# A change to a kernel

A Trainium2 kernel in raw Bass. Each change is traced through the code before it is run; then its result is given, and at the end why.

## The inputs

From the reference program:

~~~python
kernel_name = 'mk_hybrid_d1_jaxref_r8_52f1ac'
~~~

The reference program's inputs, by name, type and shape:

~~~text
L0_attn_a_x: float32 [1, 2048, 256]
L0_attn_a_Wq: float32 [256, 256]
L0_attn_a_bq: float32 [256]
L0_attn_a_Wk: float32 [64, 256]
L0_attn_a_bk: float32 [64]
L0_attn_a_Wv: float32 [64, 256]
L0_attn_a_bv: float32 [64]
L0_attn_a_Wo: float32 [256, 256]
L0_attn_a_bo: float32 [256]
L0_attn_b_Wq: float32 [256, 256]
L0_attn_b_Wk: float32 [256, 256]
L0_attn_b_Wv: float32 [256, 256]
L0_attn_b_Wo: float32 [256, 256]
L0_ffn_gate_W_packed: int32 [2048, 128]
L0_ffn_gate_scales: float32 [2048, 8]
L0_ffn_up_W_packed: int32 [2048, 128]
L0_ffn_up_scales: float32 [2048, 8]
L0_ffn_down_W_packed: int32 [256, 1024]
L0_ffn_down_scales: float32 [256, 64]
~~~

## The kernel

This version passes the check below. Parts that the changes do not touch are left out, as marked.

~~~python
from contextlib import ExitStack
import numpy as np
import concourse.bass as bass
from concourse import mybir
F32 = mybir.dt.float32
F32R = mybir.dt.float32r
I32 = mybir.dt.int32
BF16 = mybir.dt.bfloat16
ALU = mybir.AluOpType
ACT = mybir.ActivationFunctionType
AX = mybir.AxisListType
P = 128
S = 2048
D = 256
NB = S // P
KC = D // P
TW = 512
NT = S // TW
BT = TW // P
HD = 16
NHEAD = 16
# ... lines 22 to 34 stand in the diff
    phases = 0
    whole = None
    def __init__(self, nc, ctx):
        self.nc, self.ctx = nc, ctx
        Tools.phases += 1
        self.at = Tools.phases
    def sb(self, name, shape, dt=F32):
        return self.ctx.enter_context(self.nc.sbuf_tensor(f"{name}_{self.at}", shape, dt))
    def ps(self, name, shape, dt=F32):
        return self.ctx.enter_context(self.nc.psum_tensor(f"{name}_{self.at}", shape, dt))
    def sem(self, name):
        return Tools.whole.enter_context(self.nc.semaphore(f"{name}_{self.at}"))
ONE = 1
def start_from_one(eng, sems):
    for sem in sems:
        eng.sem_inc(sem, ONE)
def hold(eng, per, sem, value):
    eng.wait_ge(sem, ONE + value)
# ... lines 53 to 58 left out
def setup_phase(nc, io, per):
    with ExitStack() as ctx:
        t = Tools(nc, ctx)
        nat = t.sb("w_natural", [P, 13, D])
        ps = [t.ps(f"wt_ps{i}", [P, KC, P]) for i in range(4)]
        s_w, s_x, s_id, s_t, s_h, s_l, s_m = (t.sem(n) for n in
                                              ("s_w", "s_x", "s_id", "s_t", "s_h", "s_l", "s_m"))
        chunks = per["chunks"]
        block = ctx.enter_context(nc.Block())
        @block.sync
        def _(sp):
            for c, parts in enumerate(chunks):
                for src, row, rows, at in parts:
                    sp.dma_start(nat[at:at + rows, c, :], src[row:row + rows, :]).then_inc(s_w, 16)
            xv = io["x"].rearrange("o (b p) d -> p (o b) d", p=P)
            sp.dma_start(per["x"][:, :, :], xv).then_inc(s_x, 16)
            bq = io["bq"].rearrange("(c p o) -> p c o", p=P, o=1)
            with nc.allow_non_contiguous_dma(reason="a few hundred bias values"):
                sp.dma_start(per["bias"][:, 0:2, 0:1], bq).then_inc(s_x, 16)
                sp.dma_start(per["bias"][0:64, 2, 0:1], io["bk"].rearrange("(p o) -> p o", o=1)).then_inc(s_x, 16)
                for j in range(2):
                    sp.dma_start(per["bias"][j:P:2, 0:2, 1:2], bq[1 - j:P:2, :, :]).then_inc(s_x, 16)
                    sp.dma_start(per["bias"][j:64:2, 2, 1:2],
                                 io["bk"].rearrange("(p o) -> p o", o=1)[1 - j:64:2, :]).then_inc(s_x, 16)
                sp.dma_start(per["sign"][:, :], io["sign"]).then_inc(s_x, 16)
            sp.dma_start(per["bv"][:, :], io["bv"].partition_broadcast(P)).then_inc(s_x, 16)
            sp.dma_start(per["bo"][:, :], io["bo"].partition_broadcast(P)).then_inc(s_x, 16)
            sp.dma_start(per["cos"][:, :], io["cos"]).then_inc(per["s_rope"], 16)
            sp.dma_start(per["sin"][:, :], io["sin"]).then_inc(per["s_rope"], 16)
            for m, w in enumerate(("gate_s", "up_s")):
                sp.dma_start(per["scales"][:, :, 8 * m:8 * (m + 1)], io[w].rearrange("(n p) k -> p n k", p=P)).then_inc(per["s_scales"], 16)
            for h in range(2):
                sp.dma_start(per["scales"][:, :, 16 + 4 * h:20 + 4 * h],
                             io["down_s"][h * P:(h + 1) * P, :].rearrange("p (n k) -> p n k", k=4)).then_inc(per["s_scales"], 16)
# ... lines 93 to 115 stand in the diff
            return w[:, part, :, c * P:(c + 1) * P]
        @block.tensor
        def _(pe):
            pe.wait_ge(s_id, 1)
            pe.wait_ge(s_w, 16 * n_w)
            for c in range(len(chunks)):
                if c >= 4:
                    pe.wait_ge(s_l, c - 3)
                for k in range(KC):
                    last = pe.transpose(ps[c % 4][:, k, :], nat[:, c, k * P:(k + 1) * P], per["ident"][:, :])
                last.then_inc(s_t, 1)
        @block.scalar
        def _(act):
            for c in range(len(chunks)):
                act.wait_ge(s_t, c + 1)
                act.activation(weight(c, 0), ps[c % 4][:, :, :], ACT.Copy).then_inc(s_h, 1)
        @block.vector
        def _(dve):
            for c in range(len(chunks)):
                dve.wait_ge(s_h, c + 1)
                dve.tensor_tensor(weight(c, 1), ps[c % 4][:, :, :], weight(c, 0).bitcast(F32), ALU.subtract).then_inc(s_l, 1)
            dve.wait_ge(s_l, len(chunks))
# ... lines 138 to 144 left out
            dve.wait_ge(s_x, 16 * 10)
            for rows, c in ((P, slice(0, 2)), (64, slice(2, 3))):
                b = per["bias"][0:rows, c, 1]
                dve.tensor_scalar(b, b, per["sign"][0:rows, 0:1], None, ALU.mult)
class Dequant:
    def __init__(self, t, io, per):
        self.io, self.per = io, per
        NI = 3 * P
        self.pk = [t.sb(f"packed{i}", [P, NI], I32) for i in range(2)]
# ... lines 154 to 157 left out
        self.mf = t.sb("magnitude_f", [P, NI * 2])
        self.sf = t.sb("sign_f", [P, NI * 2])
        self.wv = t.sb("w_values", [P, 2 * NI])
        self.wt = t.sb("w_turned", [P, 2 * NI])
        self.st = [t.sb(f"w_parts{i}", [P, 2, WCH], F32R) for i in range(2)]
# ... lines 163 to 175 stand in the diff
        dve.wait_ge(self.s_ld[b], 48 * (j // 2 + 1))
        dve.wait_ge(self.s_wv, j)
        for k in range(2):
            dve.tensor_scalar(self.mg[:, :, k], self.pk[b][:, :], 4 * k, 7, ALU.logical_shift_right, ALU.bitwise_and)
            op = dve.tensor_scalar(self.sg[:, :, k], self.pk[b][:, :], 4 * k + 3, 1, ALU.logical_shift_right, ALU.bitwise_and)
        op.then_inc(self.s_x, 1)
    def over(self, act, j):
        act.wait_ge(self.s_x, j + 1)
        mg = self.mg[:, :, :].rearrange("p n k -> p (n k)")
        act.activation(self.r1[:, :], mg, ACT.Relu, bias=self.per["consts"][:, 0:1])
        act.activation(self.r2[:, :], mg, ACT.Relu, bias=self.per["consts"][:, 1:2], scale=2.0).then_inc(self.s_y, 1)
    def transpose(self, pe, j, out):
        pe.wait_ge(self.s_wv, j + 1)
        for c in range(6):
            last = pe.transpose(out[:, c // 4, (c % 4) * P:(c % 4 + 1) * P], self.wv[:, c * P:(c + 1) * P], self.per["ident"][:, :])
        return last
# ... lines 192 to 198 stand in the diff
        for j in range(NF):
            n, b = j, j % 2
            done = [0]
            def step(op):
                op.then_inc(self.s_c, 1)
                done[0] += 1
                pool.wait_ge(self.s_c, n * CH + done[0])
            pool.wait_ge(self.s_x, n + 1)
            pool.tensor_copy(mf, flat(self.mg)).then_inc(self.s_c, 1)
            done[0] += 1
            step(pool.tensor_scalar(sf, flat(self.sg), -1.0, 0.5, ALU.mult, ALU.add))
            pool.wait_ge(self.s_y, n + 1)
            step(pool.tensor_tensor(r1, r1, r2, ALU.add))
            step(pool.tensor_tensor(mf, mf, r1, ALU.add))
            step(pool.tensor_tensor(mf, mf, sf, ALU.mult))
            sc = self.per["scales"][:, bass.ds(n, 1), :].rearrange("p o s -> p (o s)")
# ... lines 215 to 221 stand in the diff
            pool.wait_ge(self.s_c, (n + 1) * CH)
            pool.tensor_tensor(self.st[b][:, 1, :], self.wt[:, :], self.st[b][:, 0, :].bitcast(F32),
                               ALU.subtract).then_inc(self.s_hl, 1)
            pool.wait_ge(self.s_hl, n + 1)
            pool.dma_start(self.per["w_scr"][bass.ds(n, 1), :, :].rearrange("o p n -> p (o n)"),
                           self.st[b][:, :, :].bitcast(F32).rearrange("p a n -> p (a n)")).then_inc(self.s_st[b], 16)
        for b in range(2):
            pool.wait_ge(self.s_st[b], 16 * NF // 2)
class NormT:
    def __init__(self, nc, t, per, slots):
        self.nc, self.per, self.slots = nc, per, slots
        self.xnt = t.sb("xnt", [P, 2, KC, S], F32R)
        self.xn = t.sb("xn", [P, BT, D])
        self.st = t.sb("ln_stats", [P, NB, 6])
        self.mv = t.sb("ln_meanvar", [P, NB, 2])
        self.sm = t.sb("ln_small", [P, 3, NB])
        self.s_c, self.s_xn, self.s_t, self.s_h, self.s_l = (t.sem(n) for n in ("ln_c", "ln_xn", "ln_t", "ln_h", "ln_l"))
    def stats(self, dve, tile):
        x, st, mv = self.per["x"], self.st, self.mv
        blocks = range(tile * BT, (tile + 1) * BT)
# ... lines 242 to 265 left out
    def norm(self, dve, tile):
        for b in range(BT):
# ... lines 268 to 270 left out
            dve.tensor_scalar(self.xn[:, b, :], self.per["x"][:, blk, :], self.mv[:, blk, 0:1],
                              self.sm[:, 1, blk:blk + 1], ALU.subtract, ALU.mult).then_inc(self.s_xn, 1)
# ... lines 273 to 282 left out
    def high(self, act, blk):
        act.wait_ge(self.s_t, blk + 1)
        act.activation(self.part(0, blk), self.slots[blk % len(self.slots)][:, :, :], ACT.Copy).then_inc(self.s_h, 1)
# ... lines 286 to 293 left out
def project_phase(nc, io, per, layer, heads):
    rope = layer == "a"
    with ExitStack() as ctx:
        t = Tools(nc, ctx)
        ps = [t.ps(f"pj_ps{i}", [P, TW]) for i in range(6)]
# ... lines 299 to 304 left out
        VB = 2
# ... lines 306 to 320 left out
        steps = [(tile, f) for tile in range(NT) for f in range(len(feats))]
        q_scr, k_scr, v_scr = per["q_scr"], per["k_scr"], per["v_scr_" + layer]
        items = []
# ... lines 324 to 338 left out
        def _(pe):
            def main(item, beside):
                beside()
                kind, n = item
                if kind == "v":
# ... lines 344 to 347 left out
                    cols = slice(n * P, (n + 1) * P)
                    for k in range(KC):
                        last = split3(pe, ps[4 + n % 2][:, 0:vn], ln.parts(k, cols),
# ... lines 351 to 354 left out
                _, at, rows, rot, _ = feats[f]
                if f == 0:
                    ln.wait_tile(pe, tile)
                cols = slice(tile * TW, (tile + 1) * TW)
# ... lines 359 to 361 left out
                for out, rotated in ((a, False), (r, True)) if rope else ((a, False),):
                    for k in range(KC):
                        o = rot if rotated else at
                        last = split3(pe, out[0:rows, :], (w(0, k, o, rows, rotated), w(1, k, o, rows, rotated)),
# ... lines 366 to 374 left out
        def _(dve):
# ... lines 376 to 386 left out
            def main(item, beside):
                kind, n = item
                if kind == "v":
# ... lines 390 to 394 left out
                    dst = vst[m % 2][:, n % VB, :, 0:HD]
# ... lines 396 to 402 left out
                _, _, rows, _, fb = feats[f]
                cols = slice(tile * TW, (tile + 1) * TW)
# ... lines 405 to 437 left out
        def _(act):
            def main(item, beside):
# ... lines 440 to 443 left out
                rows = feats[steps[n][1]][2]
# ... lines 445 to 453 left out
                act.activation(hi[b][0:rows, :], src[0:rows, :], ACT.Copy).then_inc(s_hi, 1)
# ... lines 455 to 460 left out
        def load(eng, tile, parts, s_g0=s_g0):
            cols = slice(tile * TW, (tile + 1) * TW)
            eng.wait_ge(heads.s_clr[0], heads.n_clear)
            for b in range(nbuf):
                eng.wait_ge(s_out[b], 48 * len(range(b, (tile + 1) * len(feats), nbuf)))
            if "q" in parts:
                heads.load_q(eng, 0, 0, s_g0, cols)
            if "k" in parts:
                heads.load_k(eng, 0, 0, s_g0, cols)
            if "v" in parts:
                for b in range(2):
                    eng.wait_ge(s_vd[b], 16 * (tile + 1) * (BT // VB // 2))
                heads.load_v(eng, 0, 0, s_g0, slice(tile * BT, (tile + 1) * BT))
        @block.gpsimd
        def _(pool):
            heads.clear(pool, 0)
            for n, (tile, f) in enumerate(steps):
                if rope:
                    rows = feats[f][2]
# ... lines 480 to 484 left out
            if not rope:
                load(pool, NT - 1, "kv")
                pool.wait_ge(s_g0, NT * (heads.n_qk + 16) - 16 * 4)
        @block.sync
        def _(sp):
            for tile in range(NT):
                for kind, n in items[tile]:
                    if rope and tile and (kind, n) == items[tile][2]:
                        load(sp, tile - 1, "qkv", s_g0q)
                    if kind == "v":
# ... lines 495 to 499 left out
                        continue
                    kind, _, rows, _, ft = feats[steps[n][1]]
# ... lines 502 to 504 left out
                    nh = rows // HD
                    scr = q_scr if kind == "q" else k_scr
                    rows3 = (lo, hi, hi) if kind == "q" else (hi, lo, hi)
                    for j, part in enumerate(rows3):
                        sp.dma_start(scr[h0:h0 + nh, j * HD:(j + 1) * HD, tile * TW:(tile + 1) * TW],
                                     part[b][0:rows, :].bitcast(F32)).then_inc(s_out[b], 16)
            load(sp, NT - 1, "qkv" if rope else "q", s_g0q)
# ... lines 512 to 528 stand in the diff
    maxima = tagged(0, GROUP_M[LEAD0:]) + [x for g in range(1, NG) for x in tagged(g, GROUP_M)]
# ... lines 530 to 538 stand in the diff
            cost.append(cost[-1] + COL0 + TW - P * max(0, kb - BT * t))
    late, held, at, done = [], [], 0, m_lead0
    for n, (g, t, kb) in enumerate(steps):
        s = n % (len(steps) // NG) + 1
        if s <= KNEE:
            ahead = m_lead if g else m_lead0
            upto = g * m_all + ahead + (m_all - ahead) * cost[s] / cost[KNEE]
        else:
            upto = (g + 1) * m_all + m_lead * (cost[s] - cost[KNEE]) / (cost[-1] - cost[KNEE])
        other = held
        if extra:
            other = other + [(kind, n // 10) for kind, place in (("X", 0), ("Y", 2), ("T", 6)) if n % 10 == place]
        held, part = [], []
        while at < len(maxima) and (done < upto - 1e-6 or maxima[at][0] == "R"):
# ... lines 553 to 567 left out
    out, wait = [], []
    for x in plan:
        if x[0] == "O":
            wait.append([x, 0])
            continue
        out.append(x)
        if x[0] == "PV" and wait:
# ... lines 575 to 577 left out
    return out + [x for x, _ in wait]
class Heads:
    def __init__(self, t_, per, layer):
        self.per, self.layer = per, layer
# ... lines 582 to 618 stand in the diff
        sp.dma_start(self.vg[u][:, blocks, :], v[:, blocks, bass.ds(g * self.VW, self.VW)]).then_inc(sem, 16)
def attention_phase(nc, io, per, layer, heads):
    shared, NKP = heads.shared, heads.NKP
    qt, kt, vg = ([unit[g % 2] for g in range(NG)] for unit in (heads.qt, heads.kt, heads.vg))
    extra = layer == "a"
# ... lines 624 to 731 stand in the diff
                        pe.wait_ge(s_ot, g * NT + t)
                    w0 = width(t, kb)
                    n = pvs[x] % NPR
                    for h in range(GH):
                        v = vg[g][:, kb, 0:VC] if shared else vg[g][:, kb, h * VC:(h + 1) * VC]
                        last = pe.matmul(ps_o[32 * h:32 * h + VC, w0:TW], v, pr[n][:, h, w0:TW],
                                         start=kb == 0, stop=kb == BT * (t + 1) - 1)
                    last.then_inc(s_pv, 1)
                elif x[0] == "O":
# ... lines 741 to 770 stand in the diff
                    turned = [n + 1 for y, n in ringed.items() if y[0] == "O" and (y[1], y[2]) < (g, t)]
                    act.wait_ge(s_rf, max(turned, default=0))
                    act.activation(ot[:, :], ps_o[:, :], ACT.Copy).then_inc(s_ot, 1)
        @block.gpsimd
# ... lines 775 to 818 stand in the diff
        t = Tools(nc, ctx)
        ps = [t.ps(f"at_ps{i}", [P, KC, P]) for i in range(2)]
        po = [t.ps(f"o_ps{i}", [P, D]) for i in range(2)]
        at = [t.sb(f"att_t{i}", [P, 2, KC, P], F32R) for i in range(2)]
        s_t, s_h, s_l, s_o, s_x, s_b = (t.sem(n) for n in ("s_t", "s_h", "s_l", "s_o", "s_x", "s_b"))
        att, x, wt = per["att"], per["x"], per["wt_" + layer]
        block = ctx.enter_context(nc.Block())
        @block.tensor
        def _(pe):
            def turn(b):
                if b >= 2:
                    pe.wait_ge(s_l, b - 1)
                for k in range(KC):
                    last = pe.transpose(ps[b % 2][:, k, :], att[:, b, k * P:(k + 1) * P], per["ident"][:, :])
                last.then_inc(s_t, 1)
            turn(0)
            for b in range(NB):
# ... lines 836 to 838 left out
                if b >= 2:
                    pe.wait_ge(s_x, b - 1)
                for k in range(KC):
                    a = at[b % 2]
                    last = split3(pe, po[b % 2][:, :], (a[:, 0, k, :], a[:, 1, k, :]),
                                  (wt[:, 0, k, wo:wo + D], wt[:, 1, k, wo:wo + D]), k == 0, k == KC - 1)
                last.then_inc(s_o, 1)
        @block.scalar
        def _(act):
            for b in range(NB):
# ... lines 849 to 851 left out
                act.activation(at[b % 2][:, 0, :, :], ps[b % 2][:, :, :], ACT.Copy).then_inc(s_h, 1)
        def add(dve, b):
# ... lines 854 to 856 left out
            dve.tensor_tensor(x[:, b, :], x[:, b, :], po[b % 2][:, :], ALU.add).then_inc(s_x, 1)
# ... lines 858 to 867 left out
        def _(pool):
            for b in range(NB if layer == "a" else 0):
                pool.tensor_tensor(x[:, b, :], x[:, b, :], per["bo"][:, :], ALU.add).then_inc(s_b, 1)
def mlp_phase(nc, io, per, store):
    LAG = 2
    with ExitStack() as ctx:
# ... lines 874 to 882 left out
        NI = 4
# ... lines 884 to 886 left out
        s_gu, s_sq, s_arg, s_th, s_gl, s_i, s_ih, s_il, s_d, s_dx, s_out = (t.sem(n) for n in (
# ... lines 888 to 892 left out
        def _(sp):
            for n in range(NF):
                sp.dma_start(w[:, n, :, :].bitcast(F32).rearrange("p a n -> p (a n)"), per["w_scr"][n, :, :]).then_inc(s_w[n], 16)
            if store:
# ... lines 897 to 900 left out
                sp.wait_ge(s_out, 16 * NT)
        @block.tensor
        def _(pe):
# ... lines 904 to 907 left out
            def down(i, n):
# ... lines 909 to 911 left out
                for b in range(BT):
                    c = slice(b * P, (b + 1) * P)
                    last = split3(pe, ps_d[:, b, :], (ih[n % NI][:, c], il[n % NI][:, c]),
# ... lines 915 to 917 left out
            def tile(i):
                beside = isinstance(i, int)
                cols = slice(0, TW) if beside else bass.ds(i * TW, TW)
                for n in range(NF):
# ... lines 922 to 927 left out
                    for m, out in enumerate((ps_g[n % 2], ps_u[n % 2])):
                        for k in range(KC):
                            o = (2 * m + k) * P
                            last = split3(pe, out[:, :], (w[:, n, 0, o:o + P], w[:, n, 1, o:o + P]),
# ... lines 932 to 944 left out
        def _(act):
# ... lines 946 to 948 left out
            def tile(i):
                beside = isinstance(i, int)
                def first(n):
                    act.wait_ge(s_gu, ONE + i * NF + (n + 1))
                    if not beside or n >= 2:
                        act.wait_ge(s_th, ONE + i * NF + (n - 1))
                    act.activation(ta[n % 2][:, :], ps_g[n % 2][:, :], ACT.Square, scale=B ** 0.5).then_inc(s_sq, 1)
                def third(i, n):
                    act.wait_ge(s_i, ONE + i * NF + (n + 1))
                    if not beside or n >= NI:
                        act.wait_ge(s_d, ONE + i * NF + (n - NI + 1))
                    act.activation(ih[n % NI][:, :], ti[n % 2][:, :], ACT.Copy).then_inc(s_ih, 1)
                for n in range(NF):
                    first(n)
                    act.wait_ge(s_arg, ONE + i * NF + (n + 1))
                    if not beside or n >= 2:
                        act.wait_ge(s_gl, ONE + i * NF + (n - 1))
                    act.activation(tb[n % 2][:, :], ta[n % 2][:, :], ACT.Tanh, scale=C).then_inc(s_th, 1)
# ... lines 967 to 975 left out
        def _(dve):
# ... lines 977 to 982 left out
            def add(i):
                dve.wait_ge(s_d, ONE + i * NF + NF)
                x = per["x"][:, bass.ds(i * BT, BT), :]
                dve.tensor_tensor(x, x, ps_d[:, :, :], ALU.add).then_inc(s_dx, 1)
            def tile(i):
                beside = isinstance(i, int)
                for n in range(NF):
# ... lines 990 to 992 left out
                    dve.wait_ge(s_sq, ONE + i * NF + (n + 1))
                    dve.scalar_tensor_tensor(out=ta[b][:, :], in0=ta[b][:, :], scalar=1.0, in1=ps_g[b][:, :],
                                             op0=ALU.add, op1=ALU.mult).then_inc(s_arg, 1)
                    if not beside and n == LAG:
                        add(i - 1)
                    dve.wait_ge(s_th, ONE + i * NF + (n + 1))
                    dve.scalar_tensor_tensor(out=tb[b][:, :], in0=tb[b][:, :], scalar=1.0, in1=ps_g[b][:, :],
                                             op0=ALU.add, op1=ALU.mult).then_inc(s_gl, 1)
                    dve.wait_ge(s_gl, ONE + i * NF + (n + 1))
                    if not beside or n >= 2:
                        dve.wait_ge(s_il, ONE + i * NF + (n - 1))
                    dve.scalar_tensor_tensor(out=ti[b][:, :], in0=ps_u[b][:, :], scalar=0.5, in1=tb[b][:, :],
                                             op0=ALU.mult, op1=ALU.mult).then_inc(s_i, 1)
# ... lines 1006 to 1012 left out
        def _(pool):
            start_from_one(pool, [s_il])
            with pool.Fori(0, NT) as i:
                for n in range(NF):
                    pool.wait_ge(s_ih, ONE + i * NF + (n + 1))
                    pool.tensor_tensor(il[n % NI][:, :], ti[n % 2][:, :], ih[n % NI][:, :].bitcast(F32),
                                       ALU.subtract).then_inc(s_il, 1)
def attend(nc, io, per, layer, heads):
    with ExitStack() as ctx:
        per["att"] = Tools(nc, ctx).sb("attended", [P, NB, D])
        attention_phase(nc, io, per, layer, heads)
        output_phase(nc, io, per, layer)
def build(nc, io):
    Tools.phases = 0
    with ExitStack() as ctx:
        Tools.whole = ctx
        t = Tools(nc, ctx)
        per = {
# ... lines 1031 to 1039 stand in the diff
            "v_scr_b": nc.dram_tensor("v_scr_b", (NB, P, NHEAD * VC), F32, kind="Internal").ap(),
            "w_scr": nc.dram_tensor("w_scr", (NF, P, 2 * WCH), F32, kind="Internal").ap(),
            "held": t.sem("s_held"), "s_scales": t.sem("s_scales"), "s_rope": t.sem("s_rope"), "s_w": [t.sem(f"s_w{n}") for n in range(NF)], "nkv_a": NG, "nkv_b": NHEAD,
        }
        per["chunks"] = [
# ... lines 1045 to 1048 left out
        with ExitStack() as first:
            e = Tools(nc, first)
            per.update(wt_a=e.sb("w_t_a", [P, 2, KC, 5 * P], F32R), bo=e.sb("bo", [P, D]),
                       scales=e.sb("scales", [P, NF, 24]), consts=e.sb("consts", [P, 2]))
            heads = Heads(e, per, "a")
# ... lines 1054 to 1061 left out
        with ExitStack() as second:
            heads = Heads(Tools(nc, second), per, "b")
# ... lines 1064 to 1091 left out
~~~

## The check

Each version is built for the chip and then run in the instruction-level simulator with its race detector on. The run must end, and the outputs must be finite and agree with the reference within bounds. A version can fail by a data race, a semaphore race, a deadlock, NaN or inf, wrong values, a read of memory that it has not written, or a refusal by the build. The simulator fills memory that was never written with NaN and refuses most reads of bytes that still belong to an earlier tile. The race detector takes semaphore waits and drains, with what follows from them, as order. Queue order serves between TensorE's matmuls and transposes, except in the row-tile case below; on another engine it does not order a compute instruction's write after an earlier compute instruction's read, whatever the distance. It also counts as data races, when nothing orders them, two engines on one PSUM bank and 32-partition quadrant, reads included; two matmuls from different row tiles of one tiling mode into one bank and quadrant; and two Pool instructions in which different Q7 cores both read or both write the same 16 partitions, the cores being counted from each operand's start partition. A wait on an engine's compute instruction covers its earlier compute instructions. Most reads of SBUF or PSUM bytes last written under another tensor's name are refused, padding included.

## Change 1, to the kernel above

~~~diff
--- before.py
+++ after.py
@@ -22,13 +22,13 @@
 GH = 4
 NG = NHEAD // GH
 QROWS = 3 * HD
-MROW = 2 * QROWS
+HALF = 64
+MASKED = -1.0e30
 F = 2048
 NF = F // P
 BLK = 32
 EPS = 1e-5
 SCALE = HD ** -0.5
-NEG_BIG = -3.0e38
 VC = 32
 WCH = 6 * P
 class Tools:
@@ -93,23 +93,33 @@
             sp.wait_ge(s_x, 16 * 10)
         @block.gpsimd
         def _(pool):
-            ident, mask = per["ident"], per["mask"]
+            ident = per["ident"]
             pool.memset(ident[:, :], 0.0).then_inc(s_m, 1)
-            pool.memset(mask[:, :], 0.0).then_inc(s_m, 1)
             for k, value in enumerate((-4.0, -12.0)):
                 pool.memset(per["consts"][:, k:k + 1], value).then_inc(s_m, 1)
-            pool.memset(per["ident_bf"][:, :], 0.0).then_inc(s_m, 1)
-            pool.memset(per["mask_t"][:, :], 0.0).then_inc(s_m, 1)
-            pool.wait_ge(s_m, 6)
+            pool.memset(per["half_ident"][:, :, :], 0.0).then_inc(s_m, 1)
+            for name, far in (("above", (0, 1)), ("below", (1, 0))):
+                for a in range(2):
+                    for h in range(2):
+                        pool.memset(per[name][:, a, h * HALF:(h + 1) * HALF], MASKED if (a, h) == far else 0.0).then_inc(s_m, 1)
+            pool.wait_ge(s_m, 12)
             pool.affine_select(out=ident[:, :], in_=ident[:, :], compare_op=ALU.not_equal, fill=1.0,
                                base=0, pattern=[[-1, P]], channel_multiplier=1).then_inc(s_id, 1)
-            last = mask[:, TW - P:TW]
-            pool.affine_select(out=last, in_=last, compare_op=ALU.is_ge, fill=NEG_BIG,
-                               base=0, pattern=[[-1, P]], channel_multiplier=1).then_inc(s_id, 1)
-            pool.affine_select(out=per["ident_bf"][:, :], in_=per["ident_bf"][:, :], compare_op=ALU.not_equal, fill=1.0,
-                               base=0, pattern=[[-1, P]], channel_multiplier=1).then_inc(s_id, 1)
-            pool.affine_select(out=per["mask_t"][:, :], in_=per["mask_t"][:, :], compare_op=ALU.is_ge, fill=-1.0e30,
-                               base=0, pattern=[[1, P]], channel_multiplier=-1).then_inc(s_id, 1)
+            for a in range(2):
+                cols = slice(a * HALF, (a + 1) * HALF)
+                for h in range(2):
+                    rows = slice(h * HALF, (h + 1) * HALF)
+                    pool.wait_ge(s_id, 1 + 3 * (2 * a + h))
+                    pool.affine_select(out=per["half_ident"][rows, a, cols], in_=per["half_ident"][rows, a, cols],
+                                       compare_op=ALU.not_equal, fill=1.0,
+                                       base=0, pattern=[[-1, HALF]], channel_multiplier=1).then_inc(s_id, 1)
+                    pool.affine_select(out=per["above"][rows, a, cols], in_=per["above"][rows, a, cols],
+                                       compare_op=ALU.is_ge, fill=MASKED,
+                                       base=0, pattern=[[-1, HALF]], channel_multiplier=1).then_inc(s_id, 1)
+                    pool.affine_select(out=per["below"][rows, a, cols], in_=per["below"][rows, a, cols],
+                                       compare_op=ALU.is_ge, fill=MASKED,
+                                       base=0, pattern=[[1, HALF]], channel_multiplier=-1).then_inc(s_id, 1)
+            pool.wait_ge(s_id, 13)
         n_w = sum(len(parts) for parts in chunks)
         def weight(c, part):
             w, c = (per["wt_a"], c) if c < 5 else (per["wt_b"], c - 5)
@@ -163,13 +173,14 @@
         self.s_ld = [t.sem(f"s_dq_ld{i}") for i in range(2)]
         self.s_st = [t.sem(f"s_dq_st{i}") for i in range(2)]
         self.s_x, self.s_y, self.s_c, self.s_wv, self.s_hl = (t.sem(n) for n in ("s_dq_x", "s_dq_y", "s_dq_c", "s_dq_wv", "s_dq_hl"))
-    def load(self, sp, j):
+    def load(self, act, j):
         n, b, io = j, j % 2, self.io
-        sp.wait_ge(self.s_x, max(j - 1, 0))
+        if j >= 2:
+            act.wait_ge(self.s_x, j - 1)
         for m, w in enumerate(("gate", "up")):
-            sp.dma_start(self.pk[b][:, m * P:(m + 1) * P],
+            act.dma_start(self.pk[b][:, m * P:(m + 1) * P],
                          io[w].rearrange("(n p) k -> n p k", p=P)[bass.ds(n, 1), :, :].rearrange("o p k -> p (o k)")).then_inc(self.s_ld[b], 16)
-        sp.dma_start(self.pk[b][:, 2 * P:3 * P].rearrange("p (h k) -> p h k", h=2),
+        act.dma_start(self.pk[b][:, 2 * P:3 * P].rearrange("p (h k) -> p h k", h=2),
                      io["down"].rearrange("(h p) k -> p h k", p=P)[:, :, bass.ds(n * 64, 64)]).then_inc(self.s_ld[b], 16)
     def unpack(self, dve, j):
         b = j % 2
@@ -192,7 +203,7 @@
     def fetch(self, act, j, src):
         act.wait_ge(self.s_hl, j)
         return act.activation(self.wt[:, :], src.rearrange("p a n -> p (a n)")[:, 0:WCH], ACT.Copy)
-    def values(self, pool, s_e, count):
+    def values(self, pool, s_f, count):
         flat = lambda x: x[:, :, :].rearrange("p n k -> p (n k)")
         r1, r2, mf, sf = self.r1[:, :], self.r2[:, :], self.mf[:, :], self.sf[:, :]
         CH = 6
@@ -215,7 +226,7 @@
             pool.tensor_tensor(self.wv[:, :].rearrange("p (s n) -> p s n", n=BLK),
                                self.mf[:, :].rearrange("p (s n) -> p s n", n=BLK),
                                sc.unsqueeze(2).to_broadcast([P, 24, BLK]), ALU.mult).then_inc(self.s_wv, 1)
-            pool.wait_ge(s_e, count(j))
+            pool.wait_ge(s_f, count(j))
             if j >= 2:
                 pool.wait_ge(self.s_st[b], 16 * (j // 2))
             pool.tensor_copy(self.st[b][:, 0, :], self.wt[:, :]).then_inc(self.s_c, 1)
@@ -512,17 +523,17 @@
             sp.wait_ge(s_g0q, NT * (heads.n_qk + 16) if rope else 16 * 4)
             if rope:
                 sp.wait_ge(per["s_scales"], 16 * 4)
-LEAD = 80
-LEAD0 = 40
+LEAD = 40
+LEAD0 = 20
 KNEE = 22
 COL0 = 80
-GROUP_M = [("M", t, qb, h, c) for t in range(NT) for qb in range(BT) for h in range(GH) for c in range(t + 1)]
+GROUP_M = [("M", t, qb, p, c) for t in range(NT) for qb in range(BT) for p in range(2) for c in range(t + 1)]
 def attention_plan(extra):
     def tagged(g, items):
         out = []
         for x in items:
             out.append(("M", g) + x[1:])
-            if x[2:] == (BT - 1, GH - 1, x[1]):
+            if x[2:] == (BT - 1, 1, x[1]):
                 out.append(("R", g, x[1]))
         return out
     plan = tagged(0, GROUP_M[:LEAD0])
@@ -530,9 +541,9 @@
     steps = [(g, t, kb) for g in range(NG) for t in range(NT) for kb in range(BT * (t + 1))]
     def m_cost(t, qb, c):
         return COL0 + (TW if c < t else (qb + 1) * P)
-    m_all = sum(m_cost(t, qb, c) for _, t, qb, h, c in GROUP_M)
-    m_lead = sum(m_cost(t, qb, c) for _, t, qb, h, c in GROUP_M[:LEAD])
-    m_lead0 = sum(m_cost(t, qb, c) for _, t, qb, h, c in GROUP_M[:LEAD0])
+    m_all = sum(m_cost(t, qb, c) for _, t, qb, p, c in GROUP_M)
+    m_lead = sum(m_cost(t, qb, c) for _, t, qb, p, c in GROUP_M[:LEAD])
+    m_lead0 = sum(m_cost(t, qb, c) for _, t, qb, p, c in GROUP_M[:LEAD0])
     cost = [0]
     for t in range(NT):
         for kb in range(BT * (t + 1)):
@@ -582,37 +593,24 @@
         self.shared = layer == "a"
         self.NKP = 1 if self.shared else 2
         self.qt = [t_.sb(f"qt{u}", [P, 2, S], F32R) for u in range(2)]
-        self.kt = [[[t_.sb(f"kt{u}{p}{h}", [P, S], F32R) for h in range(2)] for p in range(self.NKP)] for u in range(2)]
+        self.kt = [t_.sb(f"kt{u}", [P, self.NKP, S], F32R) for u in range(2)]
         self.VW = VC if self.shared else GH * VC
         self.vg = [t_.sb(f"vg{u}", [P, NB, self.VW]) for u in range(2)]
         self.s_clr = [t_.sem(f"s_clear{u}") for u in range(2)]
-        self.n_clear = 5 * self.NKP + 1
+        self.n_clear = 1
         self.n_qk = 16 * (4 + 2 * self.NKP)
     def clear(self, pool, u):
-        sem = self.s_clr[u]
-        flat = [x for pair in self.kt[u] for x in pair]
-        n = 0
-        for x in [x[:, :] for x in flat] + [self.qt[u][:, :, :]]:
-            pool.memset(x.bitcast(F32), 0.0).then_inc(sem, 1)
-            n += 1
-        pool.wait_ge(sem, n)
-        for k, x in enumerate(flat):
-            pool.memset(x[MROW:MROW + k % 2 + 1, :].bitcast(F32), 1.0).then_inc(sem, 1)
-            n += 1
-        pool.wait_ge(sem, n)
-        for x in flat[1::2]:
-            pool.memset(x[MROW:MROW + 1, :].bitcast(F32), 0.0).then_inc(sem, 1)
-        pool.wait_ge(sem, self.n_clear)
+        pool.memset(self.kt[u][:, :, :].bitcast(F32), 1.0).then_inc(self.s_clr[u], 1)
     def load_q(self, sp, u, g, sem, cols=slice(0, S)):
         for p in range(2):
             for h in range(2):
-                sp.dma_start(self.qt[u][QROWS * h:QROWS * (h + 1), p, cols].bitcast(F32),
+                sp.dma_start(self.qt[u][HALF * h:HALF * h + QROWS, p, cols].bitcast(F32),
                              self.per["q_scr"][bass.ds(g * GH + (2 * p + h), 1), :, cols].rearrange("o r s -> r (o s)")).then_inc(sem, 16)
     def load_k(self, sp, u, g, sem, cols=slice(0, S)):
         for p in range(self.NKP):
             for h in range(2):
                 kh = g * 1 if self.shared else g * GH + (2 * p + h)
-                sp.dma_start(self.kt[u][p][h][QROWS * h:QROWS * (h + 1), cols].bitcast(F32),
+                sp.dma_start(self.kt[u][HALF * h:HALF * h + QROWS, p, cols].bitcast(F32),
                              self.per["k_scr"][bass.ds(kh, 1), :, cols].rearrange("o r s -> r (o s)")).then_inc(sem, 16)
     def load_v(self, sp, u, g, sem, blocks=slice(0, NB)):
         v = self.per["v_scr_" + self.layer].rearrange("b p n -> p b n")
@@ -624,108 +622,119 @@
     with ExitStack() as ctx:
         t_ = Tools(nc, ctx)
         NPR = 3
+        NSB = 3
         pr = [t_.sb(f"probs{i}", [P, GH, TW]) for i in range(NPR)]
-        junk = [t_.sb(f"masked{i}", [P, TW]) for i in range(3)]
         mp = [t_.sb(f"chunk_max{i}", [P, BT, GH, NT]) for i in range(2)]
         neg = [t_.sb(f"neg_max{i}", [P, BT, GH]) for i in range(2)]
+        row = [t_.sb(f"max_row{i}", [2, 2, TW], F32R) for i in range(2)]
         ot = t_.sb("o_t", [P, TW])
         rc = [t_.sb(f"recip{i}", [P, BT * GH]) for i in range(2)]
         dq = Dequant(t_, io, per) if extra else None
-        ps_s = [t_.ps(f"ps_s{p}", [P, 2, TW]) for p in range(2)]
-        ring = [t_.ps(f"ring{i}", [P, TW]) for i in range(3)]
+        ring = [t_.ps(f"ring{i}", [P, 2, TW]) for i in range(2)]
+        ps_s = [t_.ps(f"ps_s{i}", [P, TW]) for i in range(NSB)]
         ps_o = t_.ps("ps_o", [P, TW])
         s_qk = [t_.sem(f"s_qk{u}") for u in range(2)]
         s_vg = [t_.sem(f"s_vg{u}") for u in range(2)]
-        s_rf, s_rd, s_neg, s_s, s_e, s_pv, s_ot, s_rc = (t_.sem(n) for n in (
-            "s_ring_full", "s_ring_done", "s_neg", "s_scores", "s_exp", "s_pv", "s_ot", "s_recip"))
+        s_rf, s_rd, s_ra, s_row, s_neg, s_s, s_e, s_pv, s_ot, s_rc = (t_.sem(n) for n in (
+            "s_ring_full", "s_ring_done", "s_ring_done_act", "s_max_row", "s_neg", "s_scores", "s_exp", "s_pv", "s_ot", "s_recip"))
         plan = attention_plan(extra)
-        def places(kinds, steps):
-            return {x: n for n, x in enumerate([x for x in steps if x[0] in kinds])}
-        ringed, scored, pvs = places("MO", plan), places("SRT", plan), places(("PV",), plan)
-        block_of = {x: n // 2 for x, n in places("S", plan).items()}
-        def slot(x):
-            return x[4] if x[0] == "S" else 0
-        def last_user(x):
-            return max([n + 1 for y, n in scored.items() if n < scored[x] and slot(y) == slot(x)], default=0)
-        def last_row(x):
-            rows = [y for y in scored if y[0] == "R"]
-            j = rows.index(x)
-            return scored[rows[j - 2]] + 1 if j >= 2 else 0
+        def places(kinds):
+            return {x: n for n, x in enumerate([x for x in plan if x[0] in kinds])}
+        ringed, rows, pvs, blocks = places("MORT"), places("R"), places(("PV",)), places("S")
+        by_dve, by_act = places("MO"), places("RT")
+        def scored(g, t, kb, h):
+            return 2 * blocks[("S", g, t, kb, h // 2)] + h % 2
+        half = [slice(HALF * h, HALF * (h + 1)) for h in range(2)]
+        plain = [slice(HALF * h, HALF * h + QROWS) for h in range(2)]
+        shifted = [slice(HALF * h, HALF * h + QROWS + 1) for h in range(2)]
+        ident, above, below = per["half_ident"], per["above"], per["below"]
         block = ctx.enter_context(nc.Block())
         def width(t, kb):
             return P * max(0, kb - BT * t)
         @block.sync
         def _(sp):
             sp.wait_ge(heads.s_clr[1], heads.n_clear)
-            for g in range(1, NG):
-                chunks = range((g - 1) * (NF // NG), g * (NF // NG))
-                if extra:
-                    for j in chunks[:2]:
-                        dq.load(sp, j)
-                sp.wait_ge(s_s, scored[("S", g - 1, 0, 0, 0)])
-                if g > 1:
-                    sp.wait_ge(s_pv, pvs[("PV", g - 2, NT - 1, NB - 1)] + 1)
-                heads.load_q(sp, g % 2, g, s_qk[g % 2])
-                heads.load_k(sp, g % 2, g, s_qk[g % 2])
-                heads.load_v(sp, g % 2, g, s_vg[g % 2])
-                if extra:
-                    for j in chunks[2:]:
-                        dq.load(sp, j)
-            for j in range((NG - 1) * (NF // NG), NF if extra else 0):
-                dq.load(sp, j)
+            for x, k in rows.items():
+                _, g, t = x
+                sp.wait_ge(s_ra, by_act[x] + 1)
+                sp.dma_start(qt[g][QROWS:QROWS + HALF + 1:HALF, :, t * TW:(t + 1) * TW].bitcast(F32),
+                             row[k % 2][:, :, :].bitcast(F32)).then_inc(s_row, 16)
+                if t == 0 and g + 1 < NG:
+                    if g:
+                        sp.wait_ge(s_pv, pvs[("PV", g - 1, NT - 1, NB - 1)] + 1)
+                    heads.load_q(sp, (g + 1) % 2, g + 1, s_qk[(g + 1) % 2])
+                    heads.load_k(sp, (g + 1) % 2, g + 1, s_qk[(g + 1) % 2])
+                    heads.load_v(sp, (g + 1) % 2, g + 1, s_vg[(g + 1) % 2])
         @block.tensor
         def _(pe):
+            ring_order = list(ringed)
+            def wait_slot(n):
+                if n >= 2:
+                    y = ring_order[n - 2]
+                    if y in by_dve:
+                        pe.wait_ge(s_rd, by_dve[y] + 1)
+                    else:
+                        pe.wait_ge(s_ra, by_act[y] + 1)
             def scores_for_max(x, n):
-                _, g, t, qb, h, c = x
+                _, g, t, qb, p, c = x
                 w = TW if c < t else (qb + 1) * P
                 q0 = t * TW + qb * P
-                pe.matmul(ring[n % 3][:, 0:w], qt[g][0:MROW, h // 2, q0:q0 + P],
-                          kt[g][(h // 2) % NKP][h % 2][0:MROW, c * TW:c * TW + w], start=True, stop=True).then_inc(s_rf, 1)
-            def rows(x):
+                out = ring[n % 2]
+                for h in range(2):
+                    last = pe.matmul(out[:, h, 0:w], qt[g][plain[h], p, q0:q0 + P],
+                                     kt[g][plain[h], p % NKP, c * TW:c * TW + w], start=True, stop=c < t)
+                if c == t:
+                    for a in range(2):
+                        for h in range(2):
+                            last = pe.matmul(out[:, h, w - P:w], ident[half[h], a, :], above[half[h], a, :],
+                                             start=False, stop=a == 1)
+                last.then_inc(s_rf, 1)
+            def turn_rows(x, n):
                 _, g, t = x
                 for p in range(2):
                     for b in range(BT):
-                        last = pe.transpose(ps_s[0][0:2, p, b * P:(b + 1) * P], neg[t % 2][:, b, 2 * p:2 * p + 2],
+                        last = pe.transpose(ring[n % 2][0:2, p, b * P:(b + 1) * P], neg[t % 2][:, b, 2 * p:2 * p + 2],
                                             per["ident"][:, :])
-                last.then_inc(s_s, 1)
-            n_rows = 0
+                last.then_inc(s_rf, 1)
             for x in plan:
-                if x[0] in "MO":
+                if x[0] in "MORT":
                     n = ringed[x]
-                    if n >= 3:
-                        pe.wait_ge(s_rd, n - 2)
+                    wait_slot(n)
                 if x[0] == "M":
-                    _, g, t, qb, h, c = x
-                    if (t, qb, h, c) == (0, 0, 0, 0):
-                        loads = (g + 1) // 2 * heads.n_qk
-                        pe.wait_ge(s_qk[g % 2], loads)
+                    _, g, t, qb, p, c = x
+                    if (t, qb, p, c) == (0, 0, 0, 0):
+                        pe.wait_ge(s_qk[g % 2], (g + 1) // 2 * heads.n_qk)
                     scores_for_max(x, n)
                 elif x[0] == "R":
-                    pe.wait_ge(s_neg, n_rows + 1)
-                    pe.wait_ge(s_e, last_user(x))
-                    n_rows += 1
-                    rows(x)
+                    pe.wait_ge(s_neg, rows[x] + 1)
+                    turn_rows(x, n)
                 elif x[0] == "T":
-                    pe.wait_ge(s_e, last_user(x))
-                    dq.transpose(pe, x[1], ps_s[0]).then_inc(s_s, 1)
+                    dq.transpose(pe, x[1], ring[n % 2]).then_inc(s_rf, 1)
                 elif x[0] == "S":
                     _, g, t, kb, p = x
-                    pe.wait_ge(s_e, last_user(x))
+                    m = scored(g, t, kb, 2 * p)
+                    if m + 2 > NSB:
+                        pe.wait_ge(s_e, m + 2 - NSB)
                     if kb == 0 and p == 0:
-                        pe.wait_ge(s_e, scored[("R", g, t)] + 1)
+                        pe.wait_ge(s_row, 16 * (rows[("R", g, t)] + 1))
                     w0 = width(t, kb)
+                    diagonal = kb >= BT * t
                     for h in range(2):
-                        last = pe.matmul(ps_s[p][:, h, 0:TW - w0], kt[g][p % NKP][h][:, kb * P:(kb + 1) * P],
-                                         qt[g][:, p, t * TW + w0:(t + 1) * TW],
-                                         start=True, stop=kb < BT * t)
-                    if kb >= BT * t:
-                        for h in range(2):
-                            last = pe.matmul(ps_s[p][:, h, 0:P], per["ident_bf"][:, :], per["mask_t"][:, :],
-                                             start=False, stop=True)
-                    last.then_inc(s_s, 1)
+                        op = pe.matmul(ps_s[(m + h) % NSB][:, 0:TW - w0], kt[g][shifted[h], p % NKP, kb * P:(kb + 1) * P],
+                                       qt[g][shifted[h], p, t * TW + w0:(t + 1) * TW],
+                                       start=True, stop=not diagonal)
+                        if not diagonal:
+                            op.then_inc(s_s, 1)
+                    if diagonal:
+                        for a in range(2):
+                            for h in range(2):
+                                op = pe.matmul(ps_s[(m + h) % NSB][:, 0:P], ident[half[h], a, :], below[half[h], a, :],
+                                               start=False, stop=a == 1)
+                                if a == 1:
+                                    op.then_inc(s_s, 1)
                 elif x[0] == "PV":
                     _, g, t, kb = x
-                    pe.wait_ge(s_e, scored[("S", g, t, kb, 1)] + 1)
+                    pe.wait_ge(s_e, scored(g, t, kb, GH - 1) + 1)
                     if kb == 0:
                         if t == 0:
                             pe.wait_ge(s_vg[g % 2], (g + 1) // 2 * 16)
@@ -741,30 +750,38 @@
                     _, g, t = x
                     pe.wait_ge(s_ot, g * NT + t + 1)
                     for b in range(BT):
-                        last = pe.transpose(ring[n % 3][:, b * P:(b + 1) * P], ot[:, b * P:(b + 1) * P], per["ident"][:, :])
+                        last = pe.transpose(ring[n % 2][:, 0, b * P:(b + 1) * P], ot[:, b * P:(b + 1) * P], per["ident"][:, :])
                     last.then_inc(s_rf, 1)
         @block.scalar
         def _(act):
-            def rows(x):
-                _, g, t = x
-                act.activation(qt[g][MROW:MROW + 2, :, t * TW:(t + 1) * TW], ps_s[0][0:2, :, :], ACT.Copy).then_inc(s_e, 1)
+            if extra:
+                for j in range(2):
+                    dq.load(act, j)
             for x in plan:
-                if x[0] in "SRT":
-                    act.wait_ge(s_s, scored[x] + 1)
                 if x[0] == "R":
-                    rows(x)
+                    k = rows[x]
+                    act.wait_ge(s_rf, ringed[x] + 1)
+                    if k >= 2:
+                        act.wait_ge(s_row, 16 * (k - 1))
+                    act.activation(row[k % 2][:, :, :], ring[ringed[x] % 2][0:2, :, :], ACT.Copy).then_inc(s_ra, 1)
                 elif x[0] == "Y":
                     dq.over(act, x[1])
+                    if x[1] + 2 < NF:
+                        dq.load(act, x[1] + 2)
                 elif x[0] == "T":
-                    dq.fetch(act, x[1], ps_s[0]).then_inc(s_e, 1)
+                    act.wait_ge(s_rf, ringed[x] + 1)
+                    dq.fetch(act, x[1], ring[ringed[x] % 2]).then_inc(s_ra, 1)
                 elif x[0] == "S":
                     _, g, t, kb, p = x
-                    k = block_of[x]
-                    if p == 0:
-                        act.wait_ge(s_pv, max(k - NPR + 1, 0))
+                    k = blocks[x] // 2
                     w0 = width(t, kb)
-                    act.activation(pr[k % NPR][:, 2 * p:2 * p + 2, w0:TW], ps_s[p][:, :, 0:TW - w0], ACT.Exp,
-                                   scale=SCALE).then_inc(s_e, 1)
+                    if p == 0 and k >= NPR:
+                        act.wait_ge(s_pv, k - NPR + 1)
+                    for h in (2 * p, 2 * p + 1):
+                        m = scored(g, t, kb, h)
+                        act.wait_ge(s_s, m + 1)
+                        act.activation(pr[k % NPR][:, h, w0:TW], ps_s[m % NSB][:, 0:TW - w0], ACT.Exp,
+                                       scale=SCALE).then_inc(s_e, 1)
                 elif x[0] == "PV" and x[3] == BT * (x[2] + 1) - 1:
                     _, g, t, kb = x
                     act.wait_ge(s_pv, pvs[x] + 1)
@@ -775,44 +792,40 @@
         def _(pool):
             heads.clear(pool, 1)
             if extra:
-                dq.values(pool, s_e, lambda j: scored[("T", j)] + 1)
+                dq.values(pool, s_ra, lambda j: by_act[("T", j)] + 1)
         @block.vector
         def _(dve):
             def chunk_max(x, n):
-                _, g, t, qb, h, c = x
-                dst = mp[t % 2][:, qb, h, c:c + 1]
-                if c < t:
-                    dve.tensor_reduce(dst, ring[n % 3][:, :], AX.X, ALU.max).then_inc(s_rd, 1)
-                else:
-                    w = (qb + 1) * P
-                    dve.tensor_tensor_reduce(junk[n % 3][:, 0:w], ring[n % 3][:, 0:w], per["mask"][:, TW - w:TW],
-                                             1.0, NEG_BIG, ALU.add, ALU.max, dst).then_inc(s_rd, 1)
-            def tile_max(t):
+                _, g, t, qb, p, c = x
+                w = TW if c < t else (qb + 1) * P
+                dve.tensor_reduce(mp[t % 2][:, qb, 2 * p:2 * p + 2, c], ring[n % 2][:, :, 0:w], AX.X, ALU.max).then_inc(s_rd, 1)
+            def tile_max(g, t):
+                k = rows[("R", g, t)]
+                if k >= 2:
+                    before = [y for y in rows if rows[y] == k - 2][0]
+                    dve.wait_ge(s_rf, ringed[before] + 1)
                 dve.tensor_reduce(neg[t % 2][:, :, :], mp[t % 2][:, :, :, 0:t + 1], AX.X, ALU.max, negate=True).then_inc(s_neg, 1)
-            def ends(x):
-                return x[0] == "M" and x[3:6] == (BT - 1, GH - 1, x[2])
-            for x in [x for x in plan if x[0] in "MOX"]:
+            def normalize(g, t, n):
+                o = ring[n % 2][:, 0, :].rearrange("p (q h d) -> p q h d", q=BT, h=GH)
+                k = g * NT + t
+                dve.reciprocal(rc[k % 2][:, :].rearrange("p (q h) -> p q h", q=BT), o[:, :, :, HD]).then_inc(s_rc, 1)
+                dve.wait_ge(s_rc, k + 1)
+                dst = per["att"][:, t * BT:(t + 1) * BT, g * GH * HD:(g + 1) * GH * HD]
+                dve.tensor_tensor(dst.rearrange("p b (h d) -> p b h d", h=GH), o[:, :, :, 0:HD],
+                                  rc[k % 2][:, :].rearrange("p (q h) -> p q h", q=BT).unsqueeze(3).to_broadcast([P, BT, GH, HD]),
+                                  ALU.mult).then_inc(s_rd, 1)
+            for x in plan:
                 if x[0] == "X":
                     dq.unpack(dve, x[1])
-                    continue
-                n = ringed[x]
-                dve.wait_ge(s_rf, n + 1)
-                if x[0] == "M":
-                    chunk_max(x, n)
-                    if ends(x):
-                        dve.wait_ge(s_rd, n + 1)
-                        dve.wait_ge(s_s, last_row(("R", x[1], x[2])))
-                        tile_max(x[2])
-                else:
-                    _, g, t = x
-                    o = ring[n % 3][:, :].rearrange("p (q h d) -> p q h d", q=BT, h=GH)
-                    k = g * NT + t
-                    dve.reciprocal(rc[k % 2][:, :].rearrange("p (q h) -> p q h", q=BT), o[:, :, :, HD]).then_inc(s_rc, 1)
-                    dve.wait_ge(s_rc, k + 1)
-                    dst = per["att"][:, t * BT:(t + 1) * BT, g * GH * HD:(g + 1) * GH * HD]
-                    dve.tensor_tensor(dst.rearrange("p b (h d) -> p b h d", h=GH), o[:, :, :, 0:HD],
-                                      rc[k % 2][:, :].rearrange("p (q h) -> p q h", q=BT).unsqueeze(3).to_broadcast([P, BT, GH, HD]),
-                                      ALU.mult).then_inc(s_rd, 1)
+                elif x[0] == "M":
+                    dve.wait_ge(s_rf, ringed[x] + 1)
+                    chunk_max(x, ringed[x])
+                    if x[3:] == (BT - 1, 1, x[2]):
+                        dve.wait_ge(s_rd, by_dve[x] + 1)
+                        tile_max(x[1], x[2])
+                elif x[0] == "O":
+                    dve.wait_ge(s_rf, ringed[x] + 1)
+                    normalize(x[1], x[2], ringed[x])
 def output_phase(nc, io, per, layer):
     wo = 3 * P if layer == "a" else 6 * P
     with ExitStack() as ctx:
@@ -1031,9 +1044,9 @@
             "x": t.sb("x", [P, NB, D]),
             "wt_b": t.sb("w_t_b", [P, 2, KC, 8 * P], F32R),
             "ident": t.sb("ident", [P, P]),
-            "mask": t.sb("mask", [P, TW]),
-            "ident_bf": t.sb("ident_bf", [P, P], BF16),
-            "mask_t": t.sb("mask_t", [P, P], BF16),
+            "half_ident": t.sb("half_ident", [P, 2, P], BF16),
+            "above": t.sb("mask_above", [P, 2, P], BF16),
+            "below": t.sb("mask_below", [P, 2, P], BF16),
             "q_scr": nc.dram_tensor("q_scr", (NHEAD, QROWS, S), F32, kind="Internal").ap(),
             "k_scr": nc.dram_tensor("k_scr", (NHEAD, QROWS, S), F32, kind="Internal").ap(),
             "v_scr_a": nc.dram_tensor("v_scr_a", (NB, P, NG * VC), F32, kind="Internal").ap(),
~~~

### Trace

1. Inventory.
- Constants: `MROW` and `NEG_BIG` go; `HALF = 64` and `MASKED = -1.0e30` come.
- Setup: `mask`, `ident_bf` and `mask_t` are replaced by `half_ident`, `above`, `below`; counts on `s_m` and `s_id` change.
- Dequant: loads move from SP to ACT, and `values` waits on `s_ra`.
- Plan: M items cover head pairs; `LEAD` and `LEAD0` are halved.
- Heads: `kt` becomes `[P, NKP, S]`, one memset to 1.0, `n_clear = 1`.
- Attention: ring 2 x 2 banks, `ps_s` 3 x 1 bank, new `row`, `s_ra`, `s_row`; R and T use the ring; the max row reaches `qt` by DMA.

2. Setup counts. Memsets on `s_m`: ident 1, consts 2, half_ident 1, masks 2 x 2 x 2 = 8, total 12, matching `wait_ge(s_m, 12)`. Selects: 1 + 4 x 3 = 13; the waits are 1, 4, 7, 10, then 13. Do different Q7 cores write the same partitions? A select on rows 64..127 puts core 0 on 64..79, which core 4 wrote in the memset. The wait for 12 separates those, and `s_id >= 1` separates the full-height ident select. Later selects on the same rows keep the same core mapping.

3. Mask content. `half_ident[r, a, a*64+r] = 1`, so out row a*64+r receives `above[r, a, k]`. For a=0 key half 1 is MASKED and half 0 keeps r-k >= 0. For a=1 key half 0 is 0 and half 1 keeps r-k >= 0. That masks k > q. `below` has keys on rows: a=0 keeps q-r >= 0 with half 1 open; a=1 has query half 0 MASKED. That masks key > query. Both partition halves hold the same copy, read as `ident[half[h], a, :]`. Zeros times -1e30 stay finite.

4. PSUM. 4 + 3 + 1 = 8 banks. Do two row tiles meet in one bank? In M, h=0 (rows 0..47, masks 0..63) writes ring bank 0 and h=1 (rows 64..) writes bank 1, masks included. In S, h takes `ps_s[(m + h) % 3]` and its mask matmuls take the same slot. A slot does change row tile between uses: score 0 (h=0) and score 3 (h=1) share slot 0. At m=2 the wait is `s_e >= 1`, so ACT has read score 0. In general m+1 displaces m-2, and `m + 2 - NSB = m-1` covers it. Accumulation: the first matmul has `start=True` over 0:w, so the mask's columns have their bits set and add.

5. Operand starts. `plain` is 0..47 and 64..111; `shifted` is 0..48 and 64..112. Stationary and moving start together at 0 or 64. Row 48/112 of `kt` is 1.0 from the full memset, and `load_k` overwrites only 48 rows per half. In `qt`, `48:113:64` gives rows 48 and 112. `turn_rows` puts head 2p+h on partition h, plane p, and the DMA puts it at row 48+64h, plane p: the right head. Rows 49..63 are never read.

6. First writers. Unit 0 is cleared in the projection, where `load` waits for `s_clr[0] >= 1`. Unit 1 is cleared by Pool, and SP waits for `s_clr[1]` before any load. M of group 1 waits for `s_qk[1] >= n_qk`; g=2 needs 1 on unit 0, g=3 needs 2 on unit 1. All match the loads.

7. Overwrites of `qt`, `kt`, `vg`. Loads for g+1 follow the wait on the last PV of g-1, which covers all M and S of g-1. The row DMA of g=2 into unit 0 comes after SP's wait at (1,0) on the last PV of group 0. Row DMAs touch other partitions than M's `plain` reads.

8. Ring protocol. `wait_slot(n)` waits for the consumer of n-2, on `s_rd` if M/O or `s_ra` if R/T. DVE increments `s_rd` once per M or O; ACT increments `s_ra` once per R or T, both in plan order, as `by_dve` and `by_act` count. `fetch` reads 768 of the slot's 1024 columns, which are exactly the six transposes. `ot` waits on `s_rf` with `ringed` indices, and every ringed item increments `s_rf` once.

9. DVE hazards. `tile_max` waits for its last chunk on `s_rd` and, for `neg`, on the transpose of R k-2. Is `mp[t % 2]` rewritten unordered after `tile_max` read it? The M of tile t+2 lies after R(t) in the plan; PE waited for `s_neg` there, and DVE waits for that M on `s_rf`. The smallest gap, (g,3) to (g+1,1), still has eight M between. Reduce output `[P, 2]` fits input `[P, 2, w]`.

10. `s_row` is one semaphore for successive DMAs. Can DMA k+1 be in flight with DMA k, so that `16 * (k + 1)` is met by the wrong increments? The Trainium skill's DMA page warns of exactly that. ACT at R k+1 waits only for 16k, so the order must come through PE's wait at S(k). Costs per group: M tiles 3200, 7936, 12672, 17408, total 41216; `m_lead` 19200, `m_lead0` 8768; `cost[22]` 11360, `cost[40]` 20608. For g=0, the last M before R(0,1) falls at s=2, before R(0,2) at s=11, before R(0,3) at s=22; S of tiles 0, 1, 2 start at s=1, 5, 13. Ordered. The last M before R(g+1,0) comes at s=26, after S(g,3) at 25.

11. Two close pairs remain. R(g,2), g>=1, has its last M at s=5, the step of S(g,1,0,0); `held` is carried into the next step, which fits an R placed after that S, but the lines are left out. R(g+1,1) comes near s=32, before S(g+1,0). Its DMA, however, follows SP's wait on the last PV of g. If that PV trails S(g+1,0,0,0), PE has already passed its `s_row` wait, and the order holds. The `late` list suggests PVs are deferred that way; those lines too are left out, so no printed line shows a fault here.

12. Deadlock. ACT at R k waits for DMA k-2. SP stalls after R(g,0) until the last PV of g-1; only R(g,3) needs DMA 4g+1, and 40 lead items end before tile 2 finishes at 48, so neither it nor S(g,1) precedes that PV. Tile 0's row DMA is issued before the stall.

13. Dequant on ACT. Loads 0 and 1 come first; load j+2 follows `over(j)` and `s_x >= j+1`, so `pk[b]` is free and `s_ld[b]` has one load's three DMAs at a time. Y(j) at place 2 precedes X(j+2). `values` waits for T(j)'s `s_ra`, after which `wt` is complete; `fetch` waits for `s_hl`.

14. Exp and PV. `scored(..., 3) + 1` equals four exps per block; `pr` waits for `k - NPR + 1` at p=0 with k = blocks // 2. ACT's write to `row[k % 2]` waits for `16 * (k - 1)`. Space falls: `kt` halves, which exceeds the 8 KiB of `row`.

15. Weighing. The riskiest new access is the max-row DMA into `qt` rows 48/112, counted on the shared `s_row`; it is closed by `pe.wait_ge(s_row, 16 * (rows[("R", g, t)] + 1))` together with SP's `s_pv` wait. A semaphore race is the leading alternative, should the unseen plan order differ. The forecast is a pass.

Verdict before the run: it passes the check (chance of passing: 75 in 100).

### Result

The version failed with a semaphore race.

~~~text
SemaphoreRace: PE (I-4554) waits for semaphore $164 s_max_row_7 >= 208, which can be met by SP (I-1211) (incremented it to 208) and also by SP (I-1213) (incremented it to 224): on hardware the wait may pass after either.
~~~

## Trying a fix

With `NT = 4`, the wait for 208 = 16 x 13 is PE's wait at S(3,0,0,0), for `rows` index 12, R(3,0). SP's I-1211 is DMA 12 and I-1213 is DMA 13, for R(3,1), which brings the count to 224. Step 11 relied on SP's wait on the last PV of the preceding group, but `if t == 0 and g + 1 < NG` skips that wait at g=3, so only the `s_ra` wait separates the two DMAs. ACT's wait for `16 * (k - 1)` at R k has the same weakness: DMA k-1 can be in flight beside DMA k-2. The change's shared `s_row` needs each DMA's increments ordered after the previous DMA's. A wait in SP before each issue supplies that for both readers.

~~~diff
--- before.py
+++ after.py
@@ -658,4 +658,6 @@
                 _, g, t = x
                 sp.wait_ge(s_ra, by_act[x] + 1)
+                if k:
+                    sp.wait_ge(s_row, 16 * k)
                 sp.dma_start(qt[g][QROWS:QROWS + HALF + 1:HALF, :, t * TW:(t + 1) * TW].bitcast(F32),
                              row[k % 2][:, :, :].bitcast(F32)).then_inc(s_row, 16)
~~~

DMA k starts only after all 16k earlier increments, so a later increment is ordered after those that PE or ACT counts, in both layers. The new wait cannot deadlock by itself: DMA k-1 has already been issued on SP and waits for nothing further. No count or space total changes. The remaining risk is a second fault hidden behind this one, perhaps in layer b or in the left-out plan lines; the printed hazards appear ordered, so a pass is likely. Chance of passing: 83 in 100.

The patched version passed the check.

The run confirms that ordering the row DMAs one after another clears the race and leaves outputs within bounds in the simulator; the patched version was not run on a chip. The patch cures the fault for PE's wait, and gives up any overlap of successive row DMAs. The try's words on ACT's wait are too wide: at R(3,2), where DMAs 12 and 13 are k-2 and k-1, ACT's `s_rf` wait comes first and likely follows PE's wait for 224 at S(3,1,0,0), which counts both; the message reports only PE's wait. "needs each DMA's increments ordered after the previous DMA's" is too strong: order after the wait, or a semaphore per `row` buffer with the counts adjusted, would also do.

## Why change 1 failed

An increment that a `wait_ge` does not count is safe after that wait or after the increments it counts, and DMA 13's follows neither; the Trainium skill's DMA page warns of the shared count. By its engine rule a two-partition copy uses two engines, and SP writes the other 14 counts at once. From 192, two such DMAs give 220 before any data lands, so a chip could read an old max row (not run). Previously ACT wrote the rows into `qt` itself, counted on `s_e`.

The trace in hindsight. Step 11 went wrong. It placed R(g+1,1) before S(g+1,0), the failing order, and then relied on SP's wait on the last PV of g without trying the printed condition on the last group, g = 3. Step 10 had the right suspicion and even the weak ACT wait of 16k, but it held that "the order must come through PE's wait at S(k)", checked that for the tiles of group 0 and for R(g+1,0), and left R(g+1,1) to step 11. Order after the previous DMA's full count also serves, as the patched version shows. Step 11's close, "no printed line shows a fault here", is false, and step 15 rests on the same `s_pv` wait. Step 12's stall after R(g,0) is likewise absent at g = 0 and g = 3, which does its deadlock argument no harm. For groups 1 and 2 that wait exists and likely orders the pair, though the lines that place the PV are left out, since the message names group 3's target and not an earlier one.

To carry over. When successive DMAs share one semaphore and a conditional wait is what keeps them apart, evaluate the condition on every trip, those of the last group included, and check that each DMA's issue follows the previous one's full count or the waits that must not count it.
